# A change to a kernel

A Trainium2 kernel in raw Bass for eight cores. Each change is traced through the code before it is run; then its result is given, and at the end why.

## The inputs

The reference program's inputs, by name, type and shape, before any split over the cores:

~~~text
L0_attn_x: float32 [16, 256, 256]
L0_attn_Wq: float32 [256, 2048]
L0_attn_bq: float32 [2048]
L0_attn_Wk: float32 [256, 128]
L0_attn_bk: float32 [128]
L0_attn_Wv: float32 [256, 128]
L0_attn_bv: float32 [128]
L0_attn_Wo: float32 [2048, 256]
L0_attn_bo: float32 [256]
L0_ffn_SU_ug: float32 [256]
L0_ffn_SU_dp: float32 [1024]
L0_ffn_Wscale_ug: float32 [2048]
L0_ffn_Wscale_dp: float32 [256]
L0_ffn_W_up: float32 [1024, 256]
L0_ffn_W_gate: float32 [1024, 256]
L0_ffn_W_down: float32 [256, 1024]
L1_attn_Wqkv: float32 [256, 768]
L1_attn_Wo: float32 [256, 256]
L1_ffn_W_up: float32 [1024, 256]
L1_ffn_W_gate: float32 [1024, 256]
L1_ffn_W_down: float32 [256, 1024]
L2_attn_Wc: float32 [256, 64]
L2_attn_bc: float32 [64]
L2_attn_Wcq: float32 [64, 256]
L2_attn_bcq: float32 [256]
L2_attn_Wqr: float32 [64, 128]
L2_attn_bqr: float32 [128]
L2_attn_Wckv: float32 [256, 64]
L2_attn_bckv: float32 [64]
L2_attn_Wck: float32 [64, 256]
L2_attn_bck: float32 [256]
L2_attn_Wkr: float32 [256, 128]
L2_attn_bkr: float32 [128]
L2_attn_Wv: float32 [64, 256]
L2_attn_bv: float32 [256]
L2_attn_Wo: float32 [256, 256]
L2_attn_bo: float32 [256]
L2_ffn_w1: float32 [704, 256]
L2_ffn_w2: float32 [704, 256]
L2_ffn_w3: float32 [256, 704]
L3_attn_wq: float32 [256, 256]
L3_attn_wk: float32 [64, 256]
L3_attn_wv: float32 [64, 256]
L3_attn_wo: float32 [256, 256]
L3_ffn_lut: float32 [16]
L3_ffn_gate_idx: int32 [688, 256]
L3_ffn_up_idx: int32 [688, 256]
L3_ffn_down_idx: int32 [256, 688]
~~~

## The kernel

This version passes the check below. Parts that the changes do not touch are left out, as marked.

~~~python
from contextlib import ExitStack
from dataclasses import dataclass, field
from typing import Callable
import numpy as np
import concourse.bass as bass
import concourse.mybir as mybir
from concourse.alu_op_type import AluOpType as ALU
F32 = mybir.dt.float32
F32R = mybir.dt.float32r
BF16 = mybir.dt.bfloat16
I32 = mybir.dt.int32
U8 = mybir.dt.uint8
# ... lines 13 to 17 left out
TOK = 256
TILES = TOK // P
DIM = 256
DC = DIM // P
# ... lines 22 to 25 left out
def wait(eng, sem, per, b, k):
    if per * b + k > 0:
        eng.wait_ge(sem, per * b + k)
# ... lines 29 to 31 left out
class Memory:
# ... lines 33 to 38 left out
    def sem(self, name):
        if not self.sems:
            self.ctx.callback(self.clear_semaphores)
        self.sems.append(self.nc.alloc_semaphore(f"{self.name}_{name}"))
# ... lines 43 to 46 left out
class Region:
    def __init__(self, ap):
        self.ap, self.taken = ap, 0
    def take(self, *shape, dt=F32):
        size = int(np.prod(shape))
        view = self.ap[:, self.taken:self.taken + size]
        self.taken += size
        assert self.taken <= self.ap.shape[1], (self.taken, self.ap.shape)
        if dt is not F32:
            view = view.bitcast(dt)
        if len(shape) == 1:
            return view
        axes = "abcde"[:len(shape)]
        return view.rearrange(f"p ({' '.join(axes)}) -> p {' '.join(axes)}", **dict(zip(axes, shape)))
class Room:
    def __init__(self, nc, base, name, first, size):
        self.nc, self.base, self.name, self.at, self.end = nc, base, name, first, first + size
    def take(self, *shape, dt=F32, name=""):
        tensor = self.nc.alloc_sbuf_tensor_at(f"{self.name}{name}_{self.at}", [P, *shape], dt, offset=self.base + 4 * self.at)
        self.at += -(-int(np.prod(shape)) // 8) * 8
        assert self.at <= self.end, (self.name, name, self.at, self.end)
        return tensor[:]
@dataclass(eq=False)
class Stage:
    schedule: list
    sync: Callable
    tensor: Callable
    scalar: Callable
    vector: Callable
    gpsimd: Callable
    leaves: dict = field(default_factory=dict)
def nothing(eng):
# ... lines 79 to 81 left out
def bring(order, stage, steps, behind):
    taken = [(stage, step, k) for step, k in steps]
    for step in taken:
        order.remove(step)
    at = order.index(behind) + 1
    order[at:at] = taken
def perform(nc, stages, order):
# ... lines 89 to 92 left out
    with nc.Block() as block:
        @block.sync
        def _(sp):
            play({stage: stage.sync(sp) for stage in stages})
        @block.tensor
        def _(pe):
            play({stage: stage.tensor(pe) for stage in stages})
        @block.scalar
        def _(act):
            play({stage: stage.scalar(act) for stage in stages})
        @block.vector
        def _(dve):
            play({stage: stage.vector(dve) for stage in stages})
        @block.gpsimd
        def _(pool):
# ... lines 108 to 110 left out
def share(slot, slots, count):
    return range(slot * count // slots, (slot + 1) * count // slots)
# ... lines 113 to 127 left out
class SplitWeights(Preparation):
    def __init__(self, nc, m, name, pieces, plain=(), ring=2, after=None, raw=None, within=None, start=0):
        self.nc, self.pieces, self.plain, self.RING, self.after, self.within, self.start = nc, pieces, plain, ring, after, within, start
# ... lines 131 to 134 left out
        self.hi_done, self.lo_done = m.sem(f"{name}_hi_done"), m.sem(f"{name}_lo_done")
# ... lines 136 to 138 left out
    def load(self, sp, i):
        if i >= self.RING:
            sp.wait_ge(self.lo_done, i + 1 - self.RING)
        sp.dma_start(self.raw_of(i), self.pieces[i][0]).then_inc(self.loaded[i % self.RING], 16)
    def load_ahead(self, sp):
        for i in range(self.RING):
            self.load(sp, i)
    def load_plain(self, sp):
        for target, source in self.plain:
            sp.dma_start(target, source).then_inc(self.plain_loaded, 16)
    def round_hi(self, act, i):
        if i == 0 and self.after is not None:
            self.after(act)
        act.wait_ge(self.loaded[i % self.RING], 16 * (i // self.RING + 1))
        self.nc.scalar.copy(self.pieces[i][1], self.raw_of(i)).then_inc(self.hi_done, 1)
    def rest_lo(self, dve, i):
        dve.wait_ge(self.hi_done, i + 1)
        dve.tensor_tensor(self.pieces[i][2], self.raw_of(i), f32(self.pieces[i][1]), ALU.subtract).then_inc(self.lo_done, 1)
    def due(self, slot, slots):
        within = self.within or early(slots)
        return share(slot - self.start, within - self.start, len(self.pieces)) if self.start <= slot < within else ()
    def all_split(self, eng):
        eng.wait_ge(self.lo_done, len(self.pieces))
    def all_plain(self, eng):
        eng.wait_ge(self.plain_loaded, 16 * len(self.plain))
    def sync(self, sp, slot, slots):
        if slot == 0:
            if self.after is not None:
                self.after(sp)
            self.load_plain(sp)
        for i in self.due(slot, slots):
            self.load(sp, i)
    def scalar(self, act, slot, slots):
        for i in self.due(slot, slots):
            self.round_hi(act, i)
    def vector(self, dve, slot, slots):
        for i in self.due(slot, slots):
            self.rest_lo(dve, i)
        if slot == slots - 1:
            dve.wait_ge(self.lo_done, len(self.pieces))
class OpeningWeights(SplitWeights):
# ... lines 180 to 194 stand in the diff
        self.nc.scalar.copy(self.pieces[i][1], self.raw_of(i)).then_inc(self.hi_done, 1)
class AbsoluteSums(Preparation):
    RING = 3
    def __init__(self, m, name, matrices, raw, sums, after):
        self.halves, self.raw, self.sums, self.after = [], raw, sums, after
        for source in matrices:
            size = int(np.prod(source.shape[1:])) // 2
            self.halves += [flat(source)[:, 0:size], flat(source)[:, size:2 * size]]
        self.loaded = [m.sem(f"{name}_loaded{i}") for i in range(self.RING)]
        self.summed = m.sem(f"{name}_summed")
    def raw_of(self, k):
        return self.raw[:, k % self.RING, 0:self.halves[k].shape[1]]
    def all_summed(self, eng):
        eng.wait_ge(self.summed, len(self.halves))
    def load(self, sp):
        self.after(sp)
        for k, source in enumerate(self.halves):
            if k >= self.RING:
# ... lines 213 to 219 stand in the diff
class TernaryScales(Preparation):
    def __init__(self, m, name, counts, sums, sums_ready, scales, halves, total):
        self.counts, self.sums, self.sums_ready, self.scales, self.halves, self.total = counts, sums, sums_ready, scales, halves, total
        self.ones = m.sb(f"{name}_ones", [P, P])
        self.both = m.sb(f"{name}_both", [P, len(counts)])
        self.set_up, self.totalled, self.added = m.sem(f"{name}_set_up"), m.sem(f"{name}_totalled"), m.sem(f"{name}_added")
        self.scaled, self.halved = m.sem(f"{name}_scaled"), m.sem(f"{name}_halved")
    def tensor(self, pe, slot, slots):
        if slot == 1:
            self.sums_ready(pe)
            pe.wait_ge(self.set_up, 1)
            pe.matmul(self.total, self.ones[:], self.sums, start=True, stop=True).then_inc(self.totalled, 1)
    def vector(self, dve, slot, slots):
        if slot == 0:
            dve.memset(self.ones[:], 1.0).then_inc(self.set_up, 1)
        if slot == 2:
# ... lines 236 to 243 left out
            for sign, factor in enumerate((0.5, -0.5)):
                dve.tensor_scalar(self.halves[:, sign], self.scales, factor, None, ALU.mult).then_inc(self.halved, 1)
        if slot == slots - 1:
            dve.wait_ge(self.halved, 2)
class TernaryWeights(Preparation):
    RING = 2
    def __init__(self, m, name, matrices, raw, below, after):
        self.matrices, self.raw, self.below, self.after = matrices, raw, below, after
        self.loaded = [m.sem(f"{name}_loaded{i}") for i in range(self.RING)]
        self.compared, self.done = m.sem(f"{name}_compared"), m.sem(f"{name}_done")
        self.count = 2 * len(matrices)
# ... lines 255 to 266 left out
    def vector(self, dve, slot, slots):
        for i in share(slot, slots, self.count):
            _, ternary, half, minus_half = self.matrices[i // 2]
# ... lines 270 to 278 left out
        if slot == slots - 1:
            dve.wait_ge(self.done, self.count)
class LookedUpWeights:
# ... lines 282 to 296 left out
        self.lut, self.lut_loaded, self.chunks = lut, lut_loaded, chunks
# ... lines 298 to 312 left out
        self.count = 8 * (len(chunks) + 1) + 4
        self.until = 0
    def begin(self, fraction):
        at, self.until = self.until, round(fraction * self.count)
        return LookUpSpan(self, at, self.until)
    def leaf(self, c, v):
        return (self.x0[c % 2], self.y[0], self.xa, self.y[1], self.xb, self.y[0], self.xa, self.y[1])[v]
    def fold(self, act, c, k):
# ... lines 321 to 328 left out
        of = self.index if k == 0 else self.folded[k - 1]
        self.nc.scalar.activation(self.folded[k], of, ACT.Abs, bias=self.fold_bias[:, k:k + 1]).then_inc(self.fold_ready, 1)
    def write_leaf(self, act, c, v):
# ... lines 332 to 338 left out
        self.nc.scalar.activation(self.leaf(c, v), self.low_bit[:, c % 2], ACT.Identity, scale=self.steps[:, v:v + 1],
                                  bias=self.lut[:, 2 * v:2 * v + 1]).then_inc(self.leaf_ready, 1)
# ... lines 341 to 346 left out
    def merge(self, dve, c, k):
        x0, y = self.x0[c % 2], self.y
        to, of, bit = ((x0, y[0], 1), (self.xa, y[1], 1), (x0, self.xa, 2), (self.xb, y[0], 1), (self.xa, y[1], 1),
# ... lines 350 to 356 left out
        dve.copy_predicated(to, self.bit[:, c % 2, 3 - bit], of).then_inc(self.merged, 1)
# ... lines 358 to 363 left out
    def compare(self, pool, c, k):
# ... lines 365 to 372 left out
        of = self.index if k == 0 else self.folded[k - 1]
        to = self.low_bit[:, c % 2] if k == 3 else self.bit[:, c % 2, k]
        pool.tensor_scalar(to, of, self.THRESHOLDS[k], None, ALU.is_ge).then_inc(self.compared, 1)
    def load(self, pool, c):
        if c < len(self.chunks):
            if c > 0:
                pool.wait_ge(self.fold_ready, 3 * (c - 1) + 1)
                pool.wait_ge(self.compared, 4 * (c - 1) + 1)
            pool.dma_start(self.index, self.chunks[c][0]).then_inc(self.loaded, 16)
# ... lines 382 to 397 left out
    def wait_stored(self, eng, chunks):
        for parity, stored in enumerate(self.stored):
            eng.wait_ge(stored, 16 * len(range(parity, chunks, 2)))
class LookUpSpan(Preparation):
    def __init__(self, look_up, at, until):
        self.look_up, self.at, self.until = look_up, at, until
# ... lines 404 to 411 left out
class Beside:
    def __init__(self, *preparations):
        self.preparations = preparations
    def sync(self, sp, slot, slots):
        for p in self.preparations:
            p.sync(sp, slot, slots)
    def tensor(self, pe, slot, slots):
        for p in self.preparations:
            p.tensor(pe, slot, slots)
    def scalar(self, act, slot, slots):
        for p in self.preparations:
            p.scalar(act, slot, slots)
    def vector(self, dve, slot, slots):
        for p in self.preparations:
            p.vector(dve, slot, slots)
    def gpsimd(self, pool, slot, slots):
        for p in self.preparations:
            p.gpsimd(pool, slot, slots)
class Norm:
# ... lines 431 to 469 left out
    def wait_y(self, eng, n):
        eng.wait_ge(self.y_ready, TILES * (n + 1))
    def store(self, sp, n, target, stored):
        self.wait_y(sp, n)
        sp.dma_start(target, self.x_all[:, n % SEQS]).then_inc(stored, 16)
# ... lines 475 to 495 left out
def ffn_stage(nc, m_, i, turned, norm, bank, handed_over, hidden, w, act_func, act_scale=None, mul_scale=None, down_scale=None,
# ... lines 497 to 501 left out
    first = SEQS * i
# ... lines 503 to 539 left out
    def tensor(pe):
        def turn_x(b):
# ... lines 542 to 560 left out
        def down(n):
# ... lines 562 to 567 left out
            rows = slice(0, min(P, hidden - m * P))
# ... lines 569 to 627 left out
class FoldSources:
    FACTORS = ("signs_in", "signs_hidden", "act_scale", "mul_scale", "down_scale")
    def __init__(self, m, arrays, prefix, raw_region, factors, H):
# ... lines 631 to 640 left out
        self.loaded = {n: m.sem(f"{prefix}_{n}_loaded") for n in FFN_MATRICES + ("factors", "H")}
        self.transfers = [("factors", self.factors[:], arrays[f"{prefix}_factors"]), ("H", self.H[:], arrays["hadamard"])]
        self.transfers += [(n, self.raw[n], flat(arrays[f"{prefix}_{n}"])) for n in FFN_MATRICES]
    def load(self, sp):
        for n, target, source in self.transfers:
            sp.dma_start(target, source).then_inc(self.loaded[n], 16)
    def wait(self, eng, n):
        eng.wait_ge(self.loaded[n], 16)
def fold_stage(nc, m_, sources, w, ring, ring_free):
# ... lines 650 to 665 left out
    def cross(eng, target, source, n, distance):
        pairs = dict(two=2, r=distance * sources.shape[n][1])
        to, of = target.rearrange("p (g two r) -> p g two r", **pairs), source.rearrange("p (g two r) -> p g two r", **pairs)
        eng.tensor_tensor(to[:, :, 0], of[:, :, 0], of[:, :, 1], ALU.add).then_inc(paired, 1)
        eng.tensor_tensor(to[:, :, 1], of[:, :, 0], of[:, :, 1], ALU.subtract).then_inc(paired, 1)
    def tensor(pe):
        def fold(s):
            n, i, first, count = steps[s]
# ... lines 674 to 681 left out
            at = i * sources.shape[n][1] + first
            pe.matmul(ring[s % RING][:, 0:count], sources.H[:], crossed[n][:, at:at + count], start=True, stop=True).then_inc(folded, 1)
        return {"fold": fold}
    def scalar(act):
        def fold(s):
            n, i, first, count = steps[s]
# ... lines 688 to 693 left out
    def vector(dve):
# ... lines 695 to 709 left out
        def fold(s):
            n, i, first, count = steps[s]
# ... lines 712 to 740 left out
def heads_stage(nc, m_, i, turned_x, norm, bank, handed_over, consts, heads, kv_heads, dims, scale, w, split, rope, rooms, causal=False, beside=Beside()):
    SLOT = P // (4 if 3 * dims + 1 <= QUAD else 2)
    PER_BLOCK = P // SLOT
    BLOCKS, KV_BLOCKS = heads // PER_BLOCK, kv_heads // PER_BLOCK
    Q_COLS, K_COLS = heads * dims, kv_heads * dims
# ... lines 746 to 750 left out
    PER_SEQ = PAIRS // SEQS
    PER_GROUP = PER_BLOCK
# ... lines 753 to 763 left out
    def of_pair(p):
        s, at = divmod(p, PER_SEQ)
        first = 2 * at
# ... lines 767 to 777 left out
    for slot in range(PAIRS + LAG + 4):
        g, at = divmod(slot, PER_GROUP)
# ... lines 780 to 847 left out
    for step, k in schedule:
        if step == "turn":
            n = turn_count[k] - 1
            head = n < sum(len(turns_of(g)) for g in range(AHEAD))
            at = n % 3 if head else 0
# ... lines 853 to 865 left out
    def halves(bank):
# ... lines 867 to 873 left out
    def tensor(pe):
        def turn_x(s):
# ... lines 876 to 907 left out
        def turn(k):
# ... lines 909 to 921 left out
            for b in range(2):
                for t in range(TILES):
                    last = pe.transpose(bank[:, 2 * b + t], pad[:, s, t, (2 * i + b) * P:(2 * i + b + 1) * P], consts["ident"])
            last.then_inc(turned, 1)
        def add_masks(bank, mask):
            diagonal = bank.rearrange("p (b q) -> p b q", q=P)[:, 0:3:2]
            return pe.matmul(diagonal, consts["ident_bf16"], mask.unsqueeze(1).to_broadcast([P, 2, P]), start=False, stop=True,
                             skip_group_check=True)
        def scores(p):
            s, b, first = of_pair(p)
            kb = kv_block(b)
# ... lines 933 to 938 stand in the diff
                        pe.wait_ge(*handed_over[taken])
            if p >= 2:
                pe.wait_ge(max_ready, p - 1)
            for t, (at, start, end) in enumerate(spans):
                for j in range(2):
                    last = pe.matmul(pS[p % 2][:, j, at:at + end - start], qT[:, s, b, t * P:(t + 1) * P], alone(s, kb, first + j)[:, start:end],
                                     start=t == 0, stop=not causal, skip_group_check=True)
            if causal:
                for j in range(2):
                    last = add_masks(pS[p % 2][:, j], consts["mask_qk"])
            last.then_inc(scores_ready, 1)
        def scoresT(p):
# ... lines 951 to 963 left out
        def values(n):
            s, b, _ = of_pair(2 * n)
# ... lines 966 to 972 left out
            for t, (at, start, end) in enumerate(spans_T):
                for g in range(4):
                    kv = PER_BLOCK * kv_block((first + g) // PER_BLOCK) + (first + g) % PER_BLOCK
# ... lines 976 to 988 left out
        def turn_out(s):
# ... lines 990 to 1009 left out
    def scalar(act):
        def x_split(s):
            turned_x.to_hi(act, nc, first_n - SEQS + s, X_BANKS[s])
        def values_in(s):
# ... lines 1014 to 1016 left out
            nc.scalar.copy(v[:, s, :, :, 0:dims], halves(pV)[:, :, 0:K_COLS].rearrange("p t (h d) -> p t h d", d=dims)).then_inc(v_copied, 1)
# ... lines 1018 to 1039 left out
        def exponentials(p):
# ... lines 1041 to 1160 left out
def token_stage(nc, m_, i, turned_x, norm, bank, handed_over, consts, heads, nope, rope, scale, w, split, kept, shared, big, beside=Beside()):
# ... lines 1162 to 1164 left out
    Q_COLS, R_COLS = heads * nope, 2 * heads * rope
    LATENT = P // 2
    HALF_R = rope // 2
# ... lines 1168 to 1191 left out
    sums = m_.sb("sums", [P, 2, heads])
# ... lines 1193 to 1207 left out
    def sync(sp):
        def prepare(n):
# ... lines 1210 to 1212 left out
    def tensor(pe):
        def take(n):
            if n in handed_over:
                pe.wait_ge(*handed_over[n])
        def turn_x(s):
# ... lines 1218 to 1258 left out
        def scores(n):
# ... lines 1260 to 1272 left out
            pe.matmul(bank, consts["ident"], some[:, n % 2], start=False, stop=False, skip_group_check=True).then_inc(some_used, 1)
# ... lines 1274 to 1303 left out
    def scalar(act):
# ... lines 1305 to 1317 left out
        def exponentials(n):
# ... lines 1319 to 1326 left out
    def vector(dve):
# ... lines 1328 to 1335 left out
        def rotate(n):
# ... lines 1337 to 1340 left out
            halves = pA[:, Q_COLS:2 * TOK].rearrange("p (h two d) -> p h two d", two=2, d=HALF_R)
# ... lines 1342 to 1370 left out
        def weigh(n):
            dve.wait_ge(probs_ready, n + 1)
            dve.tensor_reduce(sums[:, n % 2], probs[:, n % 2], AX.X, ALU.add).then_inc(summed, 1)
            dve.wait_ge(summed, n + 1)
            dve.reciprocal(inv_sum[:, n % 2], sums[:, n % 2]).then_inc(inverted, 1)
# ... lines 1376 to 1397 left out
        def prepare(n):
# ... lines 1399 to 1402 left out
    def gpsimd(pool):
# ... lines 1404 to 1441 left out
        def prepare(n):
# ... lines 1443 to 1448 left out
QUARTET = 4
V_COLS = 130
WIDE_PROBS = 4
class Sequence:
# ... lines 1453 to 1455 left out
    def ordinal(self, key, b):
# ... lines 1457 to 1459 left out
        if isinstance(body, int):
            before = sum(len(present(at)) for at in range(-1, body))
            return before + present(body).index(key) + 1
        before = len(present(-1)) + len(present(0)) + (body - 1) * len(self.keys)
        return before + [k for k, _ in self.keys].index(key) + 1
def wide_stage(nc, m_, i, norm, bank, consts, x_loaded, heads, scale, w, bias, split, rooms, beside=Beside(), load_ahead=()):
    WD = P
    QUARTETS = heads // QUARTET
    schedule = []
    for g in range(QUARTETS):
        for j in range(QUARTET):
            h = QUARTET * g + j
            schedule.append(("scores", h + QUARTET))
            schedule.append(("scoresT", h))
            schedule.append(("values", h - 1))
            if h == 0:
# ... lines 1476 to 1482 stand in the diff
                schedule.append(("turn_out", h - 3))
            if (h - 4) % 2 == 1:
                schedule.append(("out", h - 4))
            if j == QUARTET - 1:
                schedule.append(("turn_max", h + 1))
            if h == 7:
                schedule.append(("normalise", -heads))
# ... lines 1490 to 1504 stand in the diff
    for b in range(-1, SEQS + 2):
        for at, (step, h) in enumerate(schedule):
            if at % EVERY == 0:
                whole.append(("prepare", (b + 1) * PER_BODY + at // EVERY))
            if exists(b + h // heads):
                whole.append((step, (b + h // heads, h % heads)))
    bank_q = Sequence([((step, h % heads), -(h // heads)) for step, h in schedule if step in ("q", "k", "v")])
    bank_t = Sequence([((step, h % heads), -(h // heads)) for step, h in schedule
                       if step in ("turn_x", "turn_max", "turn_out")])
# ... lines 1514 to 1524 left out
    def halves(n):
# ... lines 1526 to 1544 left out
    def tensor(pe):
        def turn_x(k):
# ... lines 1547 to 1564 left out
        def q_(k):
# ... lines 1566 to 1568 left out
            pe.wait_ge(split.lo_done, Q_PIECE + h // QUARTET + 1)
            project(bank_q_of(("q", h), b)[:, 0], w["q"][:, :, :, h * WD:(h + 1) * WD], b, par).then_inc(projected, 1)
        def k_(k):
            b, h = k
            par = b % 2
            pe.wait_ge(emptied_t, bank_t.ordinal(("turn_x", 0), b))
            bank_q_free(("k", 0), b)
            pe.wait_ge(split.lo_done, K_PIECE + 1)
            project(bank_q_of(("k", 0), b)[:, 0], w["k"], b, par).then_inc(projected, 1)
        def v_(k):
# ... lines 1579 to 1581 left out
            pe.wait_ge(split.lo_done, V_PIECE + 1)
# ... lines 1583 to 1595 left out
                last = pe.matmul(pS[:, t], qT[:, HI, h, t * P:(t + 1) * P], kT[:, par, HI], start=t == 0, stop=True,
                                 skip_group_check=True)
            last.then_inc(scores_ready, 1)
        def scoresT(k):
            b, h = k
# ... lines 1601 to 1607 stand in the diff
                              start=t == 0 and kp == qp == HI, stop=False, skip_group_check=True)
            if h % QUARTET == 0:
                pe.wait_ge(emptied_t, bank_t.ordinal(("turn_max", h), b))
            for t in range(TILES):
                last = pe.matmul(pST[h % 2][:, t], consts["pick_row"][:, h % QUARTET], max_row[:, h // QUARTET % 2],
# ... lines 1613 to 1626 left out
        def turn_out(k):
# ... lines 1628 to 1635 left out
        def out(k):
            b, h = k
            par = b % 2
            pe.wait_ge(emptied_t, bank_t.ordinal(("turn_out", h), b))
            pe.wait_ge(split.lo_done, OUT_PIECE + h // QUARTET + 1)
# ... lines 1641 to 1650 left out
        def turn_max(k):
            b, h = k
            par = b % 2
            pe.wait_ge(max_ready, heads * b + h + QUARTET)
# ... lines 1655 to 1658 left out
        def start(_):
            pe.wait_ge(set_up, 2)
            consts["loaded"](pe)
        return {"start": start, "turn_x": turn_x, "k": k_, "v": v_, "q": q_, "scores": scores, "scoresT": scoresT, "values": values,
                "turn_out": turn_out, "out": out, "turn_max": turn_max}
    def scalar(act):
        def turned_x_hi(k):
            b, h = k
            par = b % 2
            act.wait_ge(turned, bank_t.ordinal(("turn_x", 0), b))
            nc.scalar.copy(xT[:, par, HI].rearrange("p c q -> p (c q)"), pT.rearrange("p a b -> p (a b)")).then_inc(turned_hi, 1)
        def turned_out_hi(k):
            b, h = k
            par = b % 2
            act.wait_ge(turned, bank_t.ordinal(("turn_out", h), b))
# ... lines 1674 to 1676 left out
        def k_hi(k):
            b, h = k
            par = b % 2
            if b == 0:
                act.wait_ge(split.plain_loaded, 16 * len(split.plain))
            act.wait_ge(projected, bank_q.ordinal(("k", 0), b))
            nc.scalar.activation(kT[:, par, HI], bank_q_of(("k", 0), b)[:, 0], ACT.Identity, bias=bias["k"]).then_inc(projected_hi, 1)
        def q_hi(k):
# ... lines 1685 to 1687 left out
            wait(act, scoresT_ready, heads, b, h + 1 - heads)
            nc.scalar.activation(qT[:, HI, h], bank_q_of(("q", h), b)[:, 0], ACT.Identity, bias=bias["q"][:, h:h + 1]).then_inc(projected_hi, 1)
        def exponentials(k):
            b, h = k
            par = b % 2
# ... lines 1693 to 1707 stand in the diff
            par = b % 2
            dve.wait_ge(turned_hi, hi_t.ordinal(("turn_x", 0), b))
            dve.tensor_tensor(xT[:, par, LO], pT.rearrange("p (c t) q -> p c (t q)", c=DC), f32(xT[:, par, HI]),
                              ALU.subtract).then_inc(emptied_t, 1)
        def turned_out_lo(k):
            b, h = k
            par = b % 2
            dve.wait_ge(turned_hi, hi_t.ordinal(("turn_out", h), b))
            dve.tensor_tensor(oT[:, LO, h // 2 % 2], pT.rearrange("p (n t) q -> p n (t q)", n=2),
                              f32(oT[:, HI, h // 2 % 2]), ALU.subtract).then_inc(emptied_t, 1)
        def turned_max(k):
# ... lines 1719 to 1721 left out
            wait(dve, scoresT_ready, heads, b, h + QUARTET - 2 * QUARTET)
            dve.tensor_copy(max_row[:, h // QUARTET % 2], pT[:, 0:2].rearrange("p a b -> p (a b)")).then_inc(emptied_t, 1)
        def k_lo(k):
            b, h = k
            par = b % 2
            if b == 0:
                dve.wait_ge(split.plain_loaded, 16 * len(split.plain))
# ... lines 1729 to 1744 left out
        def maxima(k):
# ... lines 1746 to 1752 left out
            dve.tensor_reduce(neg_max[:, :, h % QUARTET], pS, AX.X, ALU.max, negate=True).then_inc(max_ready, 1)
# ... lines 1754 to 1773 left out
            norm.add_and_measure(dve, first_n + b, pOut, norm.x_all[:, b])
        def normalise(k):
            norm.normalise(dve, first_n + k[0])
        def start(_):
            dve.memset(v[:], 0.0).then_inc(v_cleared, 1)
# ... lines 1779 to 1786 stand in the diff
                beside.vector(dve, slot - PER_BODY, BESIDES)
            for i in split_at(slot):
                split.rest_lo(dve, i)
        return {"start": start, "prepare": prepare, "turn_x": turned_x_lo, "turn_out": turned_out_lo, "turn_max": turned_max, "k": k_lo, "q": q_lo,
                "v": v_biased, "scores": maxima, "values": divide, "out": measure, "normalise": normalise}
    def gpsimd(pool):
        def add_bias(k):
            b, h = k
            par = b % 2
            if h == 1:
                pool.wait_ge(turned, bank_t.ordinal(("turn_x", 0), b))
# ... lines 1798 to 1802 left out
        def start(_):
            consts["filled"](pool)
            pool.wait_ge(split.plain_loaded, 16 * len(split.plain))
        def prepare(slot):
# ... lines 1807 to 1817 left out
def into_heads(order, ffn, count, heads):
    bring(order, heads, [("set_pads", 0), ("turn_x", 0)], (ffn, "down", count - 4))
    bring(order, heads, [("x_split", 0)], (ffn, "down", count - 3))
    bring(order, heads, [("sides", 0)], (ffn, "down", count - 2))
    bring(order, heads, [("sides", 1), ("v", 0)], (ffn, "measure", 1))
def from_heads(order, heads, ffn, turning, splitting, opening):
    bring(order, ffn, [("turn_x", 0)], (heads, *turning))
    bring(order, ffn, [("x_split", 0)], (ffn, "turn_x", 0) if turning == splitting else (heads, *splitting))
    bring(order, ffn, [("hidden", 0), ("beside", 0)], (heads, *opening))
    bring(order, ffn, [("hidden", 1), ("halves", 0), ("beside", 1)], (heads, "turn_out", 1))
    bring(order, ffn, [("hidden", 2), ("halves", 1), ("down", 0), ("beside", 2)], (heads, "out", 1))
LUT_DONE = {"a0": 0.35, "f0": 0.5, "a1": 0.85, "f1": 1.0}
def place_constants(m):
    return {"ident": m.sb("ident", [P, P])[:], "minus_half": m.sb("minus_half", [P, TILES])[:], "eps": m.sb("eps", [P, TILES])[:],
            "ident_bf16": m.sb("ident_bf16", [P, P], BF16)[:], "mask_qk": m.sb("mask_qk", [P, P], BF16)[:],
            "mask_kq": m.sb("mask_kq", [P, P], BF16)[:], "pick_row": m.sb("pick_row", [P, QUARTET, P], F32R)[:],
            "lut": m.sb("lut", [P, 16])[:]}
# ... lines 1835 to 1847 stand in the diff
                load_x(sp, s)
            sp.dma_start(c["lut"], arrays["f3_lut"]).then_inc(lut_loaded, 16)
            sp.dma_start(masks, arrays["masks"]).then_inc(masks_loaded, 16)
        return {"load": load}
    def scalar(act):
# ... lines 1853 to 1875 stand in the diff
    def x_to(b):
        return output[b].rearrange("(t p) d -> p t d", p=P)
    def pieces_of(prefix, w):
        pieces = []
        for n, ap in w.items():
            for first in range(0, ap.shape[3], TOK) if n == "sides" else (0,):
                columns = slice(first, min(first + TOK, ap.shape[3])) if n == "sides" else slice(0, ap.shape[3])
                pieces.append((arrays[f"{prefix}_{n}"][:, :, columns], ap[:, HI, :, columns], ap[:, LO, :, columns]))
        return pieces
    def carve(region, prefix, names, parts):
        return {n: region.take(*([parts] if parts else []), *arrays[f"{prefix}_{n}"].shape[1:], dt=F32R if parts else F32, name=f"{prefix}_{n}") for n in names}
    def plain_of(prefix, kept):
        return [(ap, arrays[f"{prefix}_{n}"]) for n, ap in kept.items()]
    with ExitStack() as ctx:
# ... lines 1890 to 1892 left out
        consts = place_constants(m)
        lut_loaded = m.sem("entries_loaded")
        x_loaded = [m.sem(f"x_loaded{s}") for s in range(SEQS)]
        lut = LookedUpWeights(m, "lut", consts["lut"], lut_loaded, [
# ... lines 1897 to 1902 left out
        halves = m.sb("halves", [P, 2, 6])
# ... lines 1904 to 1908 left out
        def bank(n, count=1):
            return psum[:, n] if count == 1 else psum[:, n:n + count]
        def room(first, size, name=""):
            return Room(nc, base, name, first, size)
        def finished(stage):
            return lambda eng: norm.wait_y(eng, SEQS * stage + SEQS - 1)
# ... lines 1915 to 1919 left out
        def heads_rooms(prefix, places, by_sin):
            return {n: room(at, size, f"{prefix}_{n}") for n, (at, size) in places.items()} | {"by_sin": by_sin}
        def kept_of(prefix, names):
            return carve(room(KEPT, 832), prefix, names, 0)
        with ExitStack() as own:
            mem = Memory(nc, own, "a0", room(A0_REST, MASKS - A0_REST, "a0_"))
            heads = 16
            raw_room = room(A0_RAW, A0_REST - A0_RAW, "a0_")
            w = {"k": raw_room.take(2, DC, P, dt=F32R), "v": raw_room.take(2, DC, TOK, dt=F32R),
                 "q": room(A0_Q, 8192, "a0_q").take(2, DC, heads * P, dt=F32R), "out": room(A0_OUT, 8192, "a0_out").take(2, heads, DIM, dt=F32R)}
            biases = mem.sb("biases", list(arrays["a0_biases"].shape))
            ends = np.cumsum([1, heads, P, DIM])
            bias = {n: biases[:, int(end - size):int(end)] for n, end, size in zip(("k", "q", "v", "out"), ends, (1, heads, P, DIM))}
            opening = Region(shared)
            kv = opening.take(DC * P + DC * TOK)
# ... lines 1935 to 1966 stand in the diff
            fold, f0_folded = fold_stage(nc, fold_mem, f0_sources, f0_w, [bank(4), bank(5)], ring_free)
            prep = Memory(nc, own, "prep", room(SMALL + 32, 136, "f0_"))
            a1 = carve(room(OF_ATTENTION, 4096), "a1", ("sides", "v", "out"), 2)
            a1_kept = kept_of("a1", ("rope",))
            a1_split = SplitWeights(nc, prep, "a1_split", pieces_of("a1", a1), plain_of("a1", a1_kept), after=finished(0), raw=room(LOW, 1024, "a1_raw").take(2, 512), start=3)
            counts = [FFN_HIDDEN[layer] * DIM for layer, _ in ternary_matrices]
            to_scales = TernaryScales(prep, "ternary", counts, absolute_sums[:], sums.all_summed, scales[:], halves, bank(5)[:, 0:2 * len(ternary_matrices)])
            f0_mem = Memory(nc, own, "f0", room(OF_HIDDEN, HIGH - OF_HIDDEN, "f0_"))
            f0 = ffn_stage(nc, f0_mem, 1, turned, norm, bank, a0.leaves | {4: f0_folded, 5: f0_folded}, FFN_HIDDEN[0], f0_w, ACT.Silu,
                           f0_sources.factor["act_scale"], f0_sources.factor["mul_scale"],
                           beside=Beside(a1_split, to_scales, lut.begin(LUT_DONE["f0"])), hidden_ready=f0_folded)
            own_shared = Region(shared)
            a1_mem = Memory(nc, own, "a1", None)
            f1_w, f1_ternary = ternary(a1_mem, 1, 0, own_shared.take(2, 1024), own_shared.take(2, 512).bitcast(BF16), lambda eng: norm.wait_y(eng, SEQS))
            a1_rooms = heads_rooms("a1", {"qT": (0, 4096), "kT": (4096, 4096), "q_pad": (LOW, 4096), "k_pad": (HIGH, 4096), "rotated": (18432, 1024),
                                    "inv_sum": (SMALL, 32), "probs": (20480, 3072), "stackedO": (16384, 1024), "o": (17408, 1024)}, own_shared)
            a1 = heads_stage(nc, a1_mem, 2, turned, norm, bank, f0.leaves, consts, 16, 16, 16, 1 / float(np.sqrt(16)), a1, a1_split, a1_kept["rope"],
                             a1_rooms, causal=True, beside=Beside(f1_ternary, lut.begin(LUT_DONE["a1"])))
            a2 = carve(room(OF_ATTENTION, 4096), "a2", ("latent", "tok", "kr", "out"), 2)
            a2_kept = kept_of("a2", ("rope", "tok_bias", "latent_bias", "out_bias"))
            a2_split = SplitWeights(nc, m, "a2_split", pieces_of("a2", a2), plain_of("a2", a2_kept), after=finished(2),
                                    raw=room(HIGH, 2048, "a2_raw").take(2, 1024), start=4)
            f1_mem = Memory(nc, own, "f1", room(OF_HIDDEN, HIGH - OF_HIDDEN, "f1_"))
            f1 = ffn_stage(nc, f1_mem, 3, turned, norm, bank, a1.leaves, FFN_HIDDEN[1], f1_w, ACT.Silu, *(scales[:, k:k + 1] for k in range(3)),
                           beside=Beside(a2_split, lut.begin(LUT_DONE["f1"])), hidden_ready=(f1_ternary.done, f1_ternary.count))
            order = in_order(start, a0, fold, f0, a1, f1)
            for what, behind in (("down1", 1), ("down2", 3), ("down4", 5), ("act", 7)):
                bring(order, fold, [("cross", what)], (a0, "values", (1, behind)))
            bring(order, fold, [("scale", "factors"), ("scale", "down")], (a0, "values", (1, 0)))
            for n in range(8):
# ... lines 1997 to 2003 stand in the diff
            bring(order, f0, [("hidden", 1), ("halves", 0), ("beside", 1)], (a0, "out", (1, 15)))
            into_heads(order, f0, 16, a1)
            from_heads(order, a1, f1, ("values", 7), ("values", 7), ("divide", 3))
            perform(nc, (start, a0, fold, f0, a1, f1), order)
        with ExitStack() as own:
            heads, nope, rope = 16, 16, 8
            a2_mem = Memory(nc, own, "a2", room(LOW, 8192, "a2_"))
            f2_w, f2_ternary = ternary(a2_mem, 2, 3, lut.buffers[:, 2:6].rearrange("p (r a) b -> p r (a b)", r=2),
                                       lut.buffers[:, 6:8].bitcast(BF16), lambda eng: lut.wait_stored(eng, len(lut.chunks)))
            a2 = token_stage(nc, a2_mem, 4, turned, norm, bank, {}, consts, heads, nope, rope, 1 / float(np.sqrt(nope + rope)), a2, a2_split, a2_kept,
                             Region(shared), room(0, 8192, "a2_big"), beside=Beside(f2_ternary))
# ... lines 2015 to 2066 left out
def layout(i):
# ... lines 2068 to 2084 left out
    halves = (np.arange(dims) % (dims // 2), np.arange(dims) < dims // 2)
    order = (np.arange(DIM // dims)[:, None] * dims + np.concatenate([np.arange(0, dims, 2), np.arange(1, dims, 2)])).ravel()
# ... lines 2087 to 2104 left out
    halves = (np.arange(rope_dims) % half, np.arange(rope_dims) < half)
# ... lines 2106 to 2108 left out
    slot = np.arange(32)
    head = 4 * (4 * (slot // 16) + slot % 4) + slot // 4 % 4
    order = (head[:, None] * rope_dims + np.arange(rope_dims)).ravel()
# ... lines 2112 to 2120 left out
def kernel(**inputs):
    import concourse.bacc as bacc
    from concourse.bass_utils import run_bass_kernel_spmd
    arrays = layout({n: np.asarray(v) for n, v in inputs.items()})
# ... lines 2125 to 2134 left out
~~~

## The check

Each version is built for the chip and then run in the instruction-level simulator with its race detector on. The run must end, and the outputs must be finite and agree with the reference within bounds. A version can fail by a data race, a semaphore race, a deadlock, NaN or inf, wrong values, a read of memory that it has not written, or a refusal by the build. The simulator fills memory that was never written with NaN and refuses most reads of bytes that still belong to an earlier tile.

## Change 1, to the kernel above

~~~diff
--- before.py
+++ after.py
@@ -180,15 +180,13 @@
     def __init__(self, nc, m, name, pieces, raws, transfers, biases):
         self.nc, self.pieces, self.raws, self.transfers, self.plain, self.after = nc, pieces, raws, transfers, [biases], None
         self.loaded = [m.sem(f"{name}_loaded{n}") for n in range(len(transfers))]
-        self.transfer_of = {piece: n for n, (_, _, of, _) in enumerate(transfers) for piece in of}
+        self.transfer_of = {piece: n for n, (_, _, of) in enumerate(transfers) for piece in of}
         self.plain_loaded = m.sem(f"{name}_plain_loaded")
         self.hi_done, self.lo_done = m.sem(f"{name}_hi_done"), m.sem(f"{name}_lo_done")
     def raw_of(self, i):
         return self.raws[i]
     def load(self, eng, n):
-        target, source, _, halved = self.transfers[n]
-        if halved:
-            eng.wait_ge(self.lo_done, halved)
+        target, source, _ = self.transfers[n]
         eng.dma_start(target, source).then_inc(self.loaded[n], 16)
     def round_hi(self, act, i):
         act.wait_ge(self.loaded[self.transfer_of[i]], 16)
@@ -213,7 +211,8 @@
                 sp.wait_ge(self.summed, k + 1 - self.RING)
             sp.dma_start(self.raw_of(k), source).then_inc(self.loaded[k % self.RING], 16)
     def vector(self, dve, slot, slots):
-        for k in share(slot - slots // 16, slots // 2, len(self.halves)) if slots // 16 <= slot < slots // 16 + slots // 2 else ():
+        first = slots // 5
+        for k in share(slot - first, slots // 2, len(self.halves)) if first <= slot < first + slots // 2 else ():
             dve.wait_ge(self.loaded[k % self.RING], 16 * (k // self.RING + 1))
             dve.tensor_reduce(self.sums[:, k:k + 1], self.raw_of(k), AX.X, ALU.add,
                               apply_absolute_value=True).then_inc(self.summed, 1)
@@ -933,6 +932,8 @@
             if p % PER_GROUP == 0:
                 pe.wait_ge(turn_copied, turn_count["q", s, b // 2])
                 pe.wait_ge(k_copied, K_TURNS * s + kb // 2 + 1)
+            if p == 0 and causal:
+                consts["cast"](pe, 4)
             if p < 2:
                 for taken in (2 * p, 2 * p + 1):
                     if taken in handed_over:
@@ -1476,7 +1477,7 @@
                 schedule.append(("turn_x", heads))
             if h == 1:
                 schedule.append(("k", heads))
-            if h == 3:
+            if h == 11:
                 schedule.append(("v", heads))
             schedule.append(("q", h + 2 * QUARTET))
             if (h - 3) % 2 == 1:
@@ -1490,15 +1491,10 @@
     EVERY = 4
     PER_BODY = -(-len(schedule) // EVERY)
     BESIDES = SEQS * PER_BODY
-    K_PIECE, V_PIECE, Q_PIECE, OUT_PIECE, AT_ONCE = 0, 1, 2, 2 + QUARTETS, 1
-    OUT_SLOT = 16
+    K_PIECE, V_PIECE, Q_PIECE, OUT_PIECE = 0, 1, 2, 2 + QUARTETS
+    SPLIT_SLOTS = (1, 2, 4, 13, 17, 21, 23, 25, 27, 29)
     def split_at(slot):
-        if slot >= OUT_SLOT:
-            slot, first = slot - OUT_SLOT, OUT_PIECE
-        else:
-            slot, first = slot - 2, AT_ONCE
-        end = OUT_PIECE if first < OUT_PIECE else len(split.pieces)
-        return [piece for piece in range(first, end) if slot == 2 * (piece - first)]
+        return [piece for piece, at in enumerate(SPLIT_SLOTS) if at == slot]
     def exists(b):
         return 0 <= b < SEQS
     whole = [("start", None)]
@@ -1601,7 +1597,7 @@
             par = b % 2
             wait(pe, probs_ready, heads, b, h - 1)
             if (b, h) == (0, 0):
-                consts["cast"](pe)
+                consts["cast"](pe, 1)
             for t in range(TILES):
                 for kp, qp in ((HI, HI), (HI, LO), (LO, HI)):
                     pe.matmul(pST[h % 2][:, t], kT[:, par, kp, t * P:(t + 1) * P], qT[:, qp, h],
@@ -1693,15 +1689,12 @@
             act.wait_ge(scoresT_ready, heads * b + h + 1)
             wait(act, values_done, heads, b, h + 1 - WIDE_PROBS)
             nc.scalar.activation(probs[:, h % WIDE_PROBS], pST[h % 2], ACT.Exp, scale=scale).then_inc(probs_ready, 1)
-        def start(_):
-            for i in range(AT_ONCE):
-                split.round_hi(act, i)
         def prepare(slot):
             if 0 <= slot - PER_BODY < BESIDES:
                 beside.scalar(act, slot - PER_BODY, BESIDES)
             for i in split_at(slot):
                 split.round_hi(act, i)
-        return {"start": start, "prepare": prepare, "turn_x": turned_x_hi, "turn_out": turned_out_hi, "k": k_hi, "q": q_hi, "scoresT": exponentials}
+        return {"prepare": prepare, "turn_x": turned_x_hi, "turn_out": turned_out_hi, "k": k_hi, "q": q_hi, "scoresT": exponentials}
     def vector(dve):
         def turned_x_lo(k):
             b, h = k
@@ -1779,8 +1772,6 @@
             dve.memset(neg_max[:], 0.0).then_inc(set_up, 1)
             dve.wait_ge(v_cleared, 1)
             dve.memset(v[:, :, :, WD:WD + 1], 1.0).then_inc(set_up, 1)
-            for i in range(AT_ONCE):
-                split.rest_lo(dve, i)
             dve.wait_ge(set_up, 2)
         def prepare(slot):
             if 0 <= slot - PER_BODY < BESIDES:
@@ -1835,13 +1826,14 @@
 def constants_stage(m, c, arrays, x_all, x_loaded, lut_loaded, masks, split):
     ident_loaded, masks_loaded, filled, cast = m.sem("ident_loaded"), m.sem("masks_loaded"), m.sem("filled"), m.sem("cast")
     c["loaded"] = lambda eng: eng.wait_ge(ident_loaded, 16)
-    c["cast"] = lambda eng: eng.wait_ge(cast, 4)
+    c["cast"] = lambda eng, count: eng.wait_ge(cast, count)
     c["filled"] = lambda eng: eng.wait_ge(filled, 2)
     def load_x(eng, s):
         eng.dma_start(x_all[:, s], arrays["x"][s]).then_inc(x_loaded[s], 16)
     def sync(sp):
         def load(_):
             sp.dma_start(c["ident"], arrays["ident"]).then_inc(ident_loaded, 16)
+            split.load_plain(sp)
             for n in range(1, 5):
                 split.load(sp, n)
             for s in range(1, SEQS):
@@ -1853,23 +1845,23 @@
         def load(_):
             load_x(act, 0)
             split.load(act, 0)
-            split.load_plain(act)
         return {"load": load}
     def vector(dve):
         def cast_all(_):
             dve.wait_ge(ident_loaded, 16)
             dve.tensor_copy(c["pick_row"], c["ident"][:, 0:QUARTET].unsqueeze(2).to_broadcast([P, QUARTET, P])).then_inc(cast, 1)
+        def cast_masks(_):
             dve.tensor_copy(c["ident_bf16"], c["ident"]).then_inc(cast, 1)
             dve.wait_ge(masks_loaded, 16)
             for i, n in enumerate(("mask_qk", "mask_kq")):
                 dve.tensor_copy(c[n], masks[:, i]).then_inc(cast, 1)
-        return {"cast": cast_all}
+        return {"cast": cast_all, "masks": cast_masks}
     def gpsimd(pool):
         def fill(_):
             pool.memset(c["minus_half"], -0.5).then_inc(filled, 1)
             pool.memset(c["eps"], LN_EPS).then_inc(filled, 1)
         return {"load": fill}
-    return Stage([("load", 0), ("cast", 0)], sync, nothing, scalar, vector, gpsimd)
+    return Stage([("load", 0), ("cast", 0), ("masks", 0)], sync, nothing, scalar, vector, gpsimd)
 A0_Q, A0_OUT, A0_QT, A0_RAW, A0_REST, MASKS = 0, 8192, 16384, 24576, 29184, 37056
 OF_ATTENTION, LOW, SMALL, KEPT, OF_HIDDEN, HIGH, OF_FFN = 8192, 12288, 19456, 23552, 24384, 26944, 31040
 def build(nc, arrays, output, looked_up):
@@ -1935,32 +1927,33 @@
             k_end = DC * P
             split_pieces = [(None, w["k"][:, HI], w["k"][:, LO]), (None, w["v"][:, HI], w["v"][:, LO])]
             raws = [kv[:, 0:k_end].rearrange("p (a b) -> p a b", a=DC), kv[:, k_end:].rearrange("p (a b) -> p a b", a=DC)]
-            transfers = [(kv, arrays["a0_kv"], (0, 1), 0)]
+            transfers = [(kv, arrays["a0_kv"], (0, 1))]
             for g in range(heads // QUARTET):
                 columns = slice(g * QUARTET * P, (g + 1) * QUARTET * P)
                 split_pieces.append((None, w["q"][:, HI, :, columns], w["q"][:, LO, :, columns]))
                 raws.append(opening.take(DC, QUARTET * P))
-                transfers.append((raws[-1], arrays["a0_q"][:, g], (2 + g,), 0))
+                transfers.append((raws[-1], arrays["a0_q"][:, g], (2 + g,)))
             of_out = raw_room.take(3, QUARTET * DIM)
+            out_homes = [opening.take(QUARTET * DIM)] + [of_out[:, n] for n in range(3)]
             for g in range(heads // QUARTET):
                 rows = slice(g * QUARTET, (g + 1) * QUARTET)
                 split_pieces.append((None, w["out"][:, HI, rows], w["out"][:, LO, rows]))
-                raws.append(of_out[:, g % 3].rearrange("p (a b) -> p a b", b=DIM))
-                transfers.append((raws[-1], arrays["a0_out"][:, rows], (6 + g,), 7 if g == 3 else 0))
+                raws.append(out_homes[g].rearrange("p (a b) -> p a b", b=DIM))
+                transfers.append((raws[-1], arrays["a0_out"][:, rows], (6 + g,)))
             split = OpeningWeights(nc, mem, "split", split_pieces, raws, transfers, (biases, arrays["a0_biases"]))
             sums = AbsoluteSums(mem, "sums", [arrays[f"f{layer}_{n}"] for layer, n in ternary_matrices], of_out, absolute_sums[:], split.all_split)
             def load_out(sp):
-                for n in range(5, 8):
+                for n in range(5, 9):
                     split.load(sp, n)
             def load_fold(sp):
-                sp.wait_ge(split.lo_done, 6)
+                sp.wait_ge(split.lo_done, 7)
                 f0_sources.load(sp)
             f0_sources = FoldSources(mem, arrays, "f0", shared, f0_factors, f0_H)
             rooms = {"xT": turned.xT, "qT": room(A0_QT, 8192, "a0_qT").take(2, heads, TOK, dt=F32R), "oT": mem.sb("oT", [P, 2, 2, 2, TOK], F32R)}
             masks = room(MASKS, 2 * P, "masks").take(2, P)
             start = constants_stage(mem, consts, arrays, x_all, x_loaded, lut_loaded, masks, split)
             a0, ring_free = wide_stage(nc, mem, 0, norm, bank, consts, x_loaded, heads, float(1 / np.sqrt(np.float32(P))), w, bias, split, rooms,
-                                       beside=Beside(lut.begin(LUT_DONE["a0"]), sums), load_ahead=(load_out, load_fold, lambda sp: split.load(sp, 8), sums.load))
+                                       beside=Beside(lut.begin(LUT_DONE["a0"]), sums), load_ahead=(load_out, load_fold, sums.load))
             of_f0 = room(A0_Q, 8192)
             f0_w = carve(of_f0, "f0", ("act", "mul"), 2) | {"down": rooms["qT"][:, :, 0:FFN_HIDDEN[0] // P]}
             fold_mem = Memory(nc, own, "fold", room(A0_RAW, 4096, "fold_"))
@@ -1997,7 +1990,7 @@
                 bring(order, fold, [("fold", 2 * n)], (a0, "scoresT", (1, 8 + n)))
                 bring(order, fold, [("fold", 2 * n + 1)], (a0, "values", (1, 7 + n)))
             bring(order, fold, [("cross", "mul")], (fold, "fold", 7))
-            bring(order, start, [("cast", 0)], (a0, "q", (0, 3)))
+            bring(order, start, [("masks", 0)], (a0, "q", (0, 11)))
             bring(order, f0, [("turn_x", 0)], (a0, "values", (1, 15)))
             bring(order, f0, [("x_split", 0)], (a0, "out", (1, 13)))
             bring(order, f0, [("hidden", 0), ("beside", 0)], (a0, "turn_out", (1, 15)))
~~~

### Trace

1. Hunks in order.
   - `OpeningWeights`: transfer tuples shrink to three, and the `lo_done` wait before a halved load goes.
   - `AbsoluteSums.vector`: start slot goes from `slots // 16` to `slots // 5`.
   - `heads_stage.scores`: adds `consts["cast"](pe, 4)` when causal.
   - `wide_stage`: `v` moves from h 3 to h 11, and the split slots become a table.
   - `scoresT`: waits for cast 1 instead of 4.
   - Scalar and vector `start`: no split piece is done there.
   - `constants_stage`: `cast` takes a count, the biases load on SP, and the mask casts become their own step.
   - `build`: the first out piece gets a home in `opening`, load 8 joins `load_out`, `load_fold` waits for 7, and `masks` is brought behind q (0,11).

2. Tuples and loads. Transfer 0 is kv (pieces 0, 1), 1 to 4 are q (pieces 2 to 5), and 5 to 8 are out (pieces 6 to 9). All use three fields. The removed wait protected the reuse of of_out slot 0 by the fourth out piece. Now `out_homes` gives out0 its own range in `opening` and out1..3 the three of_out slots, so nothing is reused and the removal closes.

3. Space for the new home. `opening` takes 768 + 4·1024 + 1024 = 5888 floats of `shared`. Is `shared` large enough? Its size is left out. The fold sources also live there. The crosses `down1`, `down2`, `down4` are butterflies over 8 chunks, which gives hidden 1024 and three matrices of 2048 floats, 6144 in total. If the raw matrices all sit in `shared`, 5888 fits. `raw_room`: 512 + 1024 + 3072 = 4608 = A0_REST − A0_RAW, unchanged.

4. Does `load_fold` overwrite out0 before it is read? It waits for `lo_done` 7, so pieces 0..6 are done; each `rest_lo` waits for its `hi_done`, so ACT's read is covered too. Closed.

5. Schedule positions. Each h appends scores, scoresT, values, q and either turn_out or out, which is 5, so 80. The extras are turn_x, k, v, four turn_max and normalise, 8 more. Length 88, PER_BODY = 22, first index of h: 0, 6, 12, 17, 23, 28, 33, 38, 45, ... Body −1 has slots 0..21, body 0 has 22..43, body 1 has 44..65. Step (a0,"values",(1,15)) as the last shows SEQS = 2, so BESIDES = 44.

6. Split slots against first uses.
   - Piece 0, slot 1 (index 4); k at index 9.
   - Piece 1, slot 2; v at index 63.
   - Piece 2, slot 4; q 0 at 48.
   - Piece 3, slot 13 (52); q 4 at 70.
   - Piece 4, slot 17; q 8 at body 0 index 4.
   - Piece 5, slot 21; q 12 at body 0 index 26.
   - Out pieces, slots 23, 25, 27, 29, i.e. body 0 indexes 4, 12, 20, 28; the first out is (0,1) at body 0 index 32.

   Pieces rise in order, so the `lo_done` counts keep their meaning. No deadlock here.

7. `v` at h 11. V of sequence 0 is at body −1 index 63, and values (0,0) comes in body 0 at h 1. V of sequence 1 is projected in body 0, before body 1 needs it. `bank_q` ordinals are built from the schedule, so they follow the move. Closed as far as the printed lines show.

8. Casts. `pick_row` is the first increment of `cast`, so `cast >= 1` covers scoresT. `ident_bf16` and both masks are used only when causal, and PE waits for 4 at p == 0 before any `add_masks`. The masks step sits on DVE behind q (0,11), long before a1. The biases still raise `plain_loaded` by 16 once. Closed.

9. `AbsoluteSums` start. Is `lo_done` 10 reached before DVE waits for the first half? first = 44 // 5 = 8, absolute slot 30; piece 9 is finished at slot 29. `share(0,22,12)` is empty, so k = 0 falls at slot 31. SP can load, and there is no cycle.

10. `AbsoluteSums` end. Six matrices give 12 halves over 22 slots. k = 8 is at slot 46 (16·12//22 = 8), k = 9 at slot 48 (18·12//22 = 9, 19·12//22 = 10), k = 10 at 50, k = 11 at 51. Before the change first was 2, so k = 11 fell at slot 45, body 1 index 4. Who takes those bytes next?

11. `fold_mem` is `room(A0_RAW, 4096)`. of_out lies at A0_RAW + 1536 .. + 4608. So the fold room overlaps of_out slot 0 fully, slot 1 fully, and half of slot 2. `("cross", "down1")` is brought behind values (1,1), which is body 1 h 2, index 14, between slot 47 (index 12) and slot 48 (index 16). `down2` follows values (1,3), index 25, between slots 50 and 51. In the old timing every reduce was issued before both.

12. Which bytes? The crossed down matrix is 8·256 = 2048 floats and the room holds exactly two such buffers, which fits `mul` being crossed only behind fold 7. The layout lines are left out. A first buffer at 0..2048 overlaps ring slot 0 at 1536..2048; a second at 2048..4096 overlaps all three ring slots. So either choice for `down1` hits the ring.

13. Is anything ordering them? Half 9 goes to ring slot 0 after `summed >= 7`, so its DMA is issued around slot 43 and its data waits there until the reduce at slot 48. The cross at index 14 writes over it before DVE has waited for `loaded[0]` of half 9. Halves 10 and 11 are loaded after `summed` 8 and 9, so those DMAs run beside the crosses too. `fold_stage` receives sources, w, ring and ring_free, and no handle on `sums`. `f0_sources.load` is issued before `sums.load`, so its semaphores say nothing about the sums. Lines 695 to 709 are left out, but a DVE wait there for all sums would stall instead, since the same queue holds the later reduces.

14. Weighing. Splitting, casts, the out0 home and the v move hold. The riskiest effect is that the sums now end at slot 51 in a ring that the fold claims from body 1 index 14. The first thing met should be unordered access: the cross's write against the DMA write of half 9 in of_out. Wrong scales would follow behind it. The forecast is a data race.

Verdict before the run: it fails with a data race (chance of passing: 14 in 100).

### Result

The version failed with a data race.

~~~text
RaceCondition: Single-core race (core 0)
WRITE(fold_one_24576_67) without proper synchronization with prior op WRITE(a0__26112_54) that updates a0_sums_loaded0 to 64, but this WRITE only waited on a0_sums_loaded0 >= 48. The prior op is SDMA packets on HWDGE queue of SP (qSPDynamicHW) engines 0,1,2,3,4,5,6,7,8,9,10,11,12,13,14,15 (#27 on engine 0).
Prior Instruction I-142 :  SP DMACopy wait:S[a0_sums_summed]>=7 out=[dt.float32@a0__26112_54_set:[[3072, 128], [1, 768]]] in=[dt.float32@in_f2_mul_set+768:[[1536, 128], [1, 768]]] queue=qSPDynamicHW mode=Copy oob_is_err=True cce_op=AluOpType.bypass single_packet=False ant_dge_precooked=True  update:S[a0_sums_loaded0]+=16
Current Instruction I-3943 : DVE TensorTensor wait:S[fold_factors_scaled]>=3 out=[dt.float32@fold_one_24576_67_set:[[2048, 128], [1, 2048]]] in=[dt.float32@all_shared_set+4096:[[6144, 128], [1, 2048]], dt.float32@all_f0_factors_set+26:[[282, 128], [0, 8], [1, 256]]] op=AluOpType.mult  update:S[fold_down_scaled]++1
~~~

## Trying a fix

Step 13 found it: `a0__26112_54` is half 9's DMA, bringing `a0_sums_loaded0` to 64; DVE had waited for 48. The overwriter `fold_one_24576_67` is `("scale", "down")`, behind values (1,0), before step 13's cross. Repair: finish every reduce before it, yet start after piece 9; shortening the span does both.

~~~diff
--- before.py
+++ after.py
@@ -212,6 +212,6 @@
             sp.dma_start(self.raw_of(k), source).then_inc(self.loaded[k % self.RING], 16)
     def vector(self, dve, slot, slots):
-        first = slots // 5
-        for k in share(slot - first, slots // 2, len(self.halves)) if first <= slot < first + slots // 2 else ():
+        first, span = slots // 5, 3 * slots // 8
+        for k in share(slot - first, span, len(self.halves)) if first <= slot < first + span else ():
             dve.wait_ge(self.loaded[k % self.RING], 16 * (k // self.RING + 1))
             dve.tensor_reduce(self.sums[:, k:k + 1], self.raw_of(k), AX.X, ALU.add,
~~~

With 44 slots, `first` is 8 and `span` 16: half 0 falls at absolute slot 31, after piece 9 at slot 29, and half 11 at slot 45. That is body 1 index 4, ahead of values (1,0) at index 8, as in the passing kernel. All twelve halves are still covered and the ring's waits remain. The main risk is a later fault hidden so far, such as the moved mask casts or `v`; the printed orders support both, so a pass is likely. Chance of passing: 84 in 100.

The patched version passed the check.

The run confirms that no reported fault remains; the patched version was not run on a chip. The patch cures the order: DVE takes half 11 at slot 45, having waited for every load into the ring before the down scaling. It gives up the wider spacing, packing twelve reduces into 16 slots instead of 22, but keeps the later start. The safety still rests on slot positions.

## Why change 1 failed

The DMA page of the Trainium skill gives the rule: only the full completion increment shows that a load has landed. A write into a reused room must be ordered after the completion of each load there. Before the change, `slots // 16` = 2 ended the reduces at slot 45, so DVE's own waits came first. A chip would be harmed: the scale lands on unread bytes of the half, or the DMA lands on the fold's.

The trace in hindsight. The forecast was right. Steps 10, 11 and 13 decided it: late reduces, overlapping rooms, a half loaded but not yet waited for.

Step 14, "the fold claims from body 1 index 14", is false: `("scale", "down")` stands behind values (1,0), at index 8. Steps 13 and 14 also name "the cross" as the writer; the message reports `AluOpType.mult`, the down scaling.

Step 12 left the buffer layout open. The message settles it for the first buffer: 2048 floats from 24576. Step 3's guess of 6144 floats for `shared` is confirmed, and step 13's doubt about a hidden wait in the fold is settled: none orders this pair.

To carry over. When work placed by slot is moved later in a schedule, compare its last slot with every step brought in from another stage that reuses its buffer, starting with the earliest one, and check that each such step is ordered after the completion of every load into those bytes and after the reads of them.
